# A change to a kernel

A Trainium2 kernel in raw Bass. Each change is traced through the code before it is run; then its result is given, and at the end why.

## The inputs

From the reference program:

~~~python
kernel_name = 'mk_decoder_preln_d1_seqx_r2_241b6b'
~~~

The reference program's inputs, by name, type and shape:

~~~text
x: float32 [8, 224, 512]
ctx_1024: float32 [8, 750, 512]
L0_attn_mask: int32 [2, 1024]
L0_attn_q_w: float32 [512, 512]
L0_attn_q_b: float32 [512]
L0_attn_k_w: float32 [512, 512]
L0_attn_k_b: float32 [512]
L0_attn_v_w: float32 [512, 512]
L0_attn_v_b: float32 [512]
L0_attn_out_w: float32 [512, 512]
L0_attn_out_b: float32 [512]
L0_xattn_Wq: float32 [512, 512]
L0_xattn_bq: float32 [512]
L0_xattn_Wkv: float32 [512, 1024]
L0_xattn_bkv: float32 [1024]
L0_xattn_Wo: float32 [512, 512]
L0_xattn_bo: float32 [512]
L0_ffn_Wr: float32 [8, 512]
L0_ffn_br: float32 [8]
L0_ffn_Wl1: float32 [8, 512, 2048]
L0_ffn_bl1: float32 [8, 2048]
L0_ffn_Wl2: float32 [8, 1024, 512]
L0_ffn_bl2: float32 [8, 512]
L0_ffn_biases_N: float32 [8]
~~~

## The kernel

This version passes the check below. Parts that the changes do not touch are left out, as marked.

~~~python
from contextlib import ExitStack
import numpy as np
import concourse.bass as bass
from concourse import mybir
F32 = mybir.dt.float32
F32R = mybir.dt.float32r
I32 = mybir.dt.int32
U32 = mybir.dt.uint32
ALU = mybir.AluOpType
ACT = mybir.ActivationFunctionType
AX = mybir.AxisListType
P = 128
BANK = 512
B, S, D = 8, 224, 512
# ... lines 15 to 25 left out
DMA = 16
# ... lines 27 to 30 left out
def as_f32(ap):
    return ap.bitcast(F32)
def slope(h):
    return float(np.float32(2.0 ** (-8.0 * (h + 1) / HEADS)))
class Core:
# ... lines 36 to 46 left out
    def sb(self, name, shape, dt=F32):
        return self.stack.enter_context(self.nc.sbuf_tensor(name, shape, dt))
    def bank(self, name):
        return self.stack.enter_context(self.nc.psum_tensor(name, [P, BANK], F32))
    def sem(self, name):
        self.sems.append(self.nc.alloc_semaphore(name=name))
        return self.sems[-1]
def linear_phase(nc, sems, tag, *, src, rows, tiles, chunks, ident, weights, stats_ln,
# ... lines 55 to 63 left out
    with Core(nc, sems) as c:
# ... lines 65 to 125 left out
        def rows_of(dram, ch):
            return dram[bass.ds(ch * N, N), :].rearrange(by_row, p=rows)
# ... lines 128 to 130 left out
        def run(step):
            def body(engine):
                with engine.Fori(0, chunks // 2 - 1) as i:
# ... lines 134 to 142 left out
        with nc.Block() as block:
            @block.gpsimd
            def _(pool):
                def load(ch, j):
# ... lines 147 to 155 left out
                    if out_proj:
                        for part in range(2):
                            pool.dma_start(as_f32(o_split[:, j, part, :, :]),
                                           out_proj[2][part].rearrange("(k p) t -> p k t", p=P)[:, :, bass.ds(ch * N, N)]).then_inc(o_loaded[j], DMA)
# ... lines 160 to 163 left out
            def _(sp):
                for i, n in enumerate(names):
# ... lines 166 to 168 left out
                    if i == 0:
# ... lines 170 to 172 left out
                        if v_out:
                            sp.dma_start(v_bias[:, :], v_out[1].partition_broadcast(P)).then_inc(bias_loaded, DMA)
                        if out_proj:
                            sp.dma_start(out_bias[:, :], out_proj[1].partition_broadcast(P)).then_inc(bias_loaded, DMA)
                        if router:
                            sp.dma_start(r_bias[:, :], router[1].partition_broadcast(P)).then_inc(bias_loaded, DMA)
# ... lines 179 to 192 left out
                def step(ch, i, j, more):
# ... lines 194 to 196 left out
                    for q, (_, _, _, dram) in enumerate(transposed):
                        for m in range(KT):
# ... lines 199 to 201 left out
                            for part, tile in enumerate((t_hi, t_lo)):
                                sp.dma_start(dram[m, part, :, bass.ds(ch * N, N)], as_f32(tile[:, j, q, m, :])).then_inc(stored[j], DMA)
# ... lines 204 to 219 left out
            def _(pe):
# ... lines 221 to 240 left out
                def products(out, pairs):
                    for q, (a_hi, a_lo, b_hi, b_lo) in enumerate(pairs):
                        pe.matmul(out, a_hi, b_hi, start=(q == 0), stop=False)
                        pe.matmul(out, a_hi, b_lo, start=False, stop=False)
                        last = pe.matmul(out, a_lo, b_hi, start=False, stop=(q == len(pairs) - 1))
# ... lines 246 to 255 left out
                def turn(ch, i, j):
                    for k in range(KT):
                        pe.wait_ge(t_free, ch * KT + NWU + k + 1)
                        for t in range(tiles):
                            if stats_ln:
                                if k == 0:
                                    pe.wait_ge(h_ready, ch * tiles + t + 1 + AHEAD)
                                x_t = h[:, t, P * k:P * k + P]
                            else:
                                if k == 0 and t == 0:
                                    pe.wait_ge(x_loaded[j], (i + 1) * n_parts * DMA)
                                x_t = x_in[:, j, t, P * k:P * k + P]
                            last = pe.transpose(t_bank[(NWU + k) % 2][:, rows * t:rows * t + rows], x_t, ident[0:rows, 0:rows])
                        last.then_inc(t_ready, 1)
                def step(ch, i, j, more):
# ... lines 271 to 282 left out
                    if more and not router:
                        turn(ch + 1, i1, j1)
# ... lines 285 to 292 left out
                    if router:
# ... lines 294 to 300 left out
                        if more:
                            turn(ch + 1, i1, j1)
# ... lines 303 to 305 left out
                turn(0, 0, 0)
                run(step)(pe)
            @block.scalar
            def _(act):
# ... lines 310 to 329 left out
                def turn(ch, j):
                    for k in range(KT):
                        act.wait_ge(t_ready, ch * KT + NWU + k + 1)
                        act.activation((hT_f if router else hT_hi)[:, j, k, :], t_bank[(NWU + k) % 2][:, 0:N], ACT.Copy).then_inc(hi_ready, 1)
                def step(ch, i, j, more):
# ... lines 335 to 345 left out
                    if more:
                        turn(ch + 1, 1 - j)
                root(0)
                turn(0, 0)
                run(step)(act)
            @block.vector
            def _(dve):
# ... lines 353 to 356 left out
                for i, n in enumerate(names):
                    for k in range(KT):
# ... lines 359 to 361 left out
                        dve.scalar_tensor_tensor(w_lo[n][:, k, :], raw, weights[n][2], as_f32(w_hi[n][:, k, :]),
                                                 ALU.mult, ALU.subtract).then_inc(t_free, 1)
# ... lines 364 to 378 left out
                def normalise(ch, i, j):
# ... lines 380 to 398 left out
                    for t in range(tiles):
                        dve.tensor_scalar(h[:, t, :], x[:, j, t, :], mv[:, t, 0:1], rstd[:, t:t + 1],
                                          ALU.subtract, ALU.mult).then_inc(h_ready, 1)
                def turn(ch, j):
                    for k in range(KT):
                        dve.wait_ge(hi_ready, ch * KT + NWU + k + 1)
                        if router:
                            dve.sem_inc(t_free, 1)
                        else:
                            dve.tensor_tensor(hT_lo[:, j, k, :], t_bank[(NWU + k) % 2][:, 0:N], as_f32(hT_hi[:, j, k, :]), ALU.subtract).then_inc(t_free, 1)
                def step(ch, i, j, more):
# ... lines 410 to 416 left out
                    for q in range(n_t):
                        for m in range(KT):
                            dve.wait_ge(ohi_ready, ch * (n_t * KT) + q * KT + m + 1)
                            dve.scalar_tensor_tensor(t_lo[:, j, q, m, :], o_bank[k % OUT][:, 0:N], b_col[:, q, m:m + 1], as_f32(t_hi[:, j, q, m, :]),
                                                     ALU.add, ALU.subtract).then_inc(out_free, 1)
                            k += 1
                    if more and not router:
                        turn(ch + 1, j1)
# ... lines 425 to 431 left out
                    if more and router:
                        turn(ch + 1, j1)
# ... lines 434 to 437 left out
                turn(0, 0)
# ... lines 439 to 448 left out
def attention_phase(nc, sems, tag, *, q, k, v, oT, keys, key_rows, ident, alibi):
# ... lines 450 to 459 left out
    with Core(nc, sems) as c:
# ... lines 461 to 519 left out
        def later(r, i, n):
# ... lines 521 to 523 left out
        def run(engine, step, peeled=1):
            with engine.Fori(0, ROUNDS - peeled) as r:
# ... lines 526 to 530 left out
        with nc.Block() as block:
            @block.gpsimd
            def _(pool):
# ... lines 534 to 577 left out
                def reset(s, i):
# ... lines 579 to 581 left out
                    pool.memset(as_f32(q_st[96:100, i, :, :]), 0.0).then_inc(reset_done, 1)
                    pool.wait_ge(reset_done, s + 1 + SLOTS)
                def split(s, r, i):
# ... lines 585 to 590 left out
                    pool.tensor_tensor(o_split[:, w, 1, :], o_f[:, :], as_f32(o_split[:, w, 0, :]), ALU.subtract).then_inc(osplit_ready, 1)
# ... lines 592 to 595 left out
                def step(s, r, i, more):
                    if more(1):
                        weigh(s + 1, later(r, i, 1)[1])
# ... lines 599 to 602 left out
            def _(sp):
                def load_qk(rnd, i):
                    b, g = batch_of(rnd, i), i % GROUPS
                    for r, (q_part, k_part) in enumerate(zip(QUERY_PARTS, KEY_PARTS)):
                        rows = slice(DH * r, DH * r + DH)
                        sp.dma_start(as_f32(q_st[rows, i, :, :]), q[g, q_part, :, bass.ds(b * S, S)]
                                     .rearrange("(h p) t -> p h t", p=DH)).then_inc(qk_loaded[i], DMA)
                        sp.dma_start(as_f32(k_st[rows, i, :, :]), k[g, k_part, :, bass.ds(b * keys, keys)]
                                     .rearrange("(h p) t -> p h t", p=DH)).then_inc(qk_loaded[i], DMA)
                def load_v(r, i):
                    b, g = batch_of(r, i), i % GROUPS
                    tiles = v[bass.ds(b * keys, keys), P * g:P * g + P].rearrange("(t p) d -> p t d", p=key_rows)
# ... lines 615 to 620 left out
                def step(s, r, i, more):
                    b, g = batch_of(r, i), i % GROUPS
                    if more(SLOTS + 1):
                        reload_qk(s + 1, *later(r, i, 1))
# ... lines 625 to 630 left out
                    sp.dma_start(oT[:, P * g:P * g + P, bass.ds(b * S, S)].rearrange("r p t -> p r t"),
                                 as_f32(o_split[:, i % 2, :, :])).then_inc(o_stored[i % 2], DMA)
# ... lines 633 to 642 left out
            def _(pe):
# ... lines 644 to 721 left out
                def step(s, r, i, more):
                    scores(s + 1, more(1) and later(r, i, 1), s + 3, more(3) and later(r, i, 3), more(2))
# ... lines 724 to 742 left out
            def _(act):
# ... lines 744 to 756 left out
                def step(s, r, i, more):
                    if more(1):
                        exps(s + 1, later(r, i, 1)[1], lambda: more(2) and minus_max(s + 2, later(r, i, 2)[1]))
                    if more(3) and alibi:
                        minus_max(s + 3, later(r, i, 3)[1])
# ... lines 762 to 780 left out
            def _(dve):
                def constants():
                    n = 0
                    dve.wait_ge(grid_ready, 2)
                    for g in range(GROUPS):
# ... lines 786 to 795 left out
                        dve.scalar_tensor_tensor(q_st[96:K2, g, :, :], as_f32(q_lin_hi[96:K2, :, :]), is_lo[96:K2, :], q_lin[96:K2, :, :],
                                                 ALU.mult, ALU.add).then_inc(dstep, 1)
                        for hd in range(4 * g, 4 * g + 4, 2):
                            dve.tensor_tensor(d_lo[:, hd // 2, :], d_f[:, hd % 4 // 2, :], as_f32(d_hi[:, hd, :]), ALU.subtract).then_inc(dstep, 1)
# ... lines 800 to 841 left out
def middle_phase(nc, sems, *, x, ctx, weights, biases, q1, k1, v1, k2, v2, q2, x1, ident):
# ... lines 843 to 895 left out
    with Core(nc, sems) as c:
# ... lines 897 to 976 left out
        turn = c.sem("m_turn")
        with nc.Block() as block:
            @block.sync
            def _(sp):
                def load_qk(s):
                    b, g, i = s // GROUPS, s % GROUPS, s % SLOTS
                    if s >= SLOTS:
                        sp.wait_ge(st_ready, 4 * (s - SLOTS + 1))
                        sp.sem_inc(turn, 1)
                    for r, (q_part, k_part) in enumerate(zip(QUERY_PARTS, KEY_PARTS)):
                        rows = slice(DH * r, DH * r + DH)
                        for tile, dram, part in ((q_st, q1, q_part), (k_st, k1, k_part)):
                            sp.dma_start(as_f32(tile[rows, i, :, :]), dram[g, part, :, S * b:S * b + S]
                                         .rearrange("(h p) t -> p h t", p=DH)).then_inc(qk_loaded[i], DMA)
                def load_v(s):
                    b, g, i = s // GROUPS, s % GROUPS, s % SLOTS
                    if s >= SLOTS:
                        sp.wait_ge(pv_done, s - SLOTS + 1)
                        sp.sem_inc(turn, 1)
# ... lines 996 to 999 left out
                def store_unit(n):
                    ch, m = unit_of(n)
                    sp.wait_ge(o_free, prod_at["ctx", ch, m] + 1)
                    sp.sem_inc(turn, 1)
                    if m < KT:
                        i = (ch * KT + m) % RING
                        for part, tile in enumerate((kt_hi, kt_lo)):
                            sp.dma_start(k2[m, part, :, CN * ch:CN * ch + CN], as_f32(tile[:, i, :])).then_inc(k_stored[i], DMA)
# ... lines 1008 to 1012 left out
                def store_x1(b):
                    sp.wait_ge(o_free, prod_at["out", b, 1] + 1)
                    sp.sem_inc(turn, 1)
                    sp.dma_start(x1[S * b:S * b + S, :].rearrange(rows2, p=QR), x_new[:, :, :]).then_inc(x1_stored, DMA)
                def store_q(b):
                    for m in range(KT):
                        sp.wait_ge(o_free, prod_at["q", b, m] + 1)
                        sp.sem_inc(turn, 1)
                        for part, tile in enumerate((qt_hi, qt_lo)):
                            sp.dma_start(q2[m, part, :, S * b:S * b + S], as_f32(tile[:, m, :])).then_inc(q_stored[m], DMA)
# ... lines 1023 to 1030 left out
                sp.dma_start(v_bias[:, :], biases["wv"].partition_broadcast(P)).then_inc(bias_loaded, DMA)
                sp.dma_start(out_bias[:, :], biases["wo"].partition_broadcast(P)).then_inc(bias_loaded, DMA)
                load_v(1)
                for s in range(STEPS):
                    if s + 2 < STEPS:
                        load_qk(s + 2)
                    if s == 0:
                        sp.wait_ge(w_ready["wk"], KT)
                        sp.sem_inc(turn, 1)
                        load_w("wo", 0)
                    if s == 2:
                        sp.wait_ge(w_ready["wv"], KT)
                        sp.sem_inc(turn, 1)
# ... lines 1044 to 1062 left out
            def _(pool):
                def load_ctx(ch):
                    if ch:
                        pool.wait_ge(t_ready, turn_at["ctx", ch - 1, KT - 1] + 1)
                        pool.sem_inc(turn, 1)
# ... lines 1068 to 1070 left out
                def load_x(b):
                    if b:
                        pool.wait_ge(t_ready, turn_at["h", b - 1, KT - 1] + 1)
                        pool.sem_inc(turn, 1)
# ... lines 1075 to 1079 left out
                def split_o(s):
# ... lines 1081 to 1086 left out
                    pool.tensor_tensor(o_split[:, 1, g, :], o_f[:, :], as_f32(o_split[:, 0, g, :]), ALU.subtract).then_inc(osplit_ready, 1)
                def split_wv():
                    for kk in range(KT):
                        pool.wait_ge(whi_ready["wv"], kk + 1)
                        pool.tensor_tensor(w_lo["wv"][:, kk, :], w_raw[:, 1, kk, :], as_f32(w_hi["wv"][:, kk, :]), ALU.subtract).then_inc(w_ready["wv"], 1)
# ... lines 1092 to 1118 left out
            def _(pe):
                def products(out, pairs):
                    for n, (a_hi, a_lo, b_hi, b_lo) in enumerate(pairs):
                        pe.matmul(out, a_hi, b_hi, start=(n == 0), stop=False)
                        pe.matmul(out, a_hi, b_lo, start=False, stop=False)
                        last = pe.matmul(out, a_lo, b_hi, start=False, stop=(n == len(pairs) - 1))
# ... lines 1125 to 1352 left out
            def _(dve):
                def split_w(n, at, scale):
                    for kk in range(KT):
                        dve.wait_ge(whi_ready[n], kk + 1)
                        dve.scalar_tensor_tensor(w_lo[n][:, kk, :], w_raw[:, at, kk, :], scale, as_f32(w_hi[n][:, kk, :]),
                                                 ALU.mult, ALU.subtract).then_inc(w_ready[n], 1)
                def turned_lo(key, lo, hi, width):
                    n = turn_at[key]
                    dve.wait_ge(thi_ready, split_at[key] + 1)
                    dve.tensor_tensor(lo, t_bank[n % 2][:, 0:width], as_f32(hi), ALU.subtract).then_inc(t_split, 1)
                def unit_done(n):
                    ch, m = unit_of(n)
                    u = prod_at["ctx", ch, m]
                    if m < KT:
                        i = (ch * KT + m) % RING
                        dve.wait_ge(ohi_ready, hi_at["ctx", ch, m] + 1)
                        dve.scalar_tensor_tensor(kt_lo[:, i, :], o_bank[u % 2][:, 0:CN], b_col[:, 0, m:m + 1], as_f32(kt_hi[:, i, :]),
                                                 ALU.add, ALU.subtract).then_inc(o_free, 1)
# ... lines 1371 to 1406 left out
                def hidden(b):
# ... lines 1408 to 1410 left out
                    for t in range(2):
                        dve.tensor_scalar(xh[:, t, :], x_new[:, t, :], mv[:, t, 0:1], rstd[:, t:t + 1], ALU.subtract, ALU.mult).then_inc(h_ready, 1)
# ... lines 1413 to 1415 left out
                def queries_lo(b):
                    for m in range(KT):
                        u = prod_at["q", b, m]
                        dve.wait_ge(ohi_ready, hi_at["q", b, m] + 1)
                        dve.scalar_tensor_tensor(qt_lo[:, m, :], o_bank[u % 2][:, 0:S], b_col[:, 1, m:m + 1], as_f32(qt_hi[:, m, :]),
                                                 ALU.add, ALU.subtract).then_inc(o_free, 1)
# ... lines 1422 to 1461 left out
EXPERTS, HID = 8, 1024
# ... lines 1463 to 1465 left out
MOE_STEPS = -(-((2 * TOK + EXPERTS * (STEP_ROWS - 1)) // STEP_ROWS) // 2) * 2
PAIRS_AT = 2 * MOE_STEPS + 1
FETCHED = MOE_STEPS + 2
HCH = 4
HC = HID // HCH
def moe_phase(nc, sems, *, score, biases, h, w1, w2, b1, b2, ident, out):
    TE = [QR, TILES, EXPERTS]
    HT = HC // P
    COLS = 3
    with Core(nc, sems) as c:
        w1_raw = c.sb("e_w1_raw", [P, HCH, KT, 2, HC])
        w2_raw = c.sb("e_w2_raw", [P, HCH, HT, D])
        w1_hi = c.sb("e_w1_hi", [P, HCH, KT, 2, HC], F32R)
        w1_lo = [c.sb("e_w1_lo0", [P, KT, 2, HC], F32R)]
        w2_hi = c.sb("e_w2_hi", [P, HCH, HT, D], F32R)
        w2_lo = c.sb("e_w2_lo", [P, HCH, HT, D], F32R)
        step_table = c.sb("e_step_table", [1, PAIRS_AT + 1], I32)
# ... lines 1483 to 1489 left out
        b1_row = c.sb("e_b1_row", [P, 2, 2, HID])
        b2_row = c.sb("e_b2_row", [P, 2, D])
        y_sb = c.sb("e_y_sb", [P, 2, D])
        zeros = c.sb("e_zeros", [P, D])
        with ExitStack() as tables:
            z = tables.enter_context(nc.sbuf_tensor("d_z", TE, F32))
            bias = tables.enter_context(nc.sbuf_tensor("d_bias", [QR, EXPERTS], F32))
# ... lines 1497 to 1503 left out
            before = tables.enter_context(nc.sbuf_tensor("d_before", [QR, TILES + 1, EXPERTS], F32))
# ... lines 1505 to 1518 left out
            iota_m = tables.enter_context(nc.sbuf_tensor("d_iota_m", [P, EXPERTS, MOST_STEPS], F32))
            over = tables.enter_context(nc.sbuf_tensor("d_over", [P, EXPERTS, MOST_STEPS], F32))
            n_steps = tables.enter_context(nc.sbuf_tensor("d_n_steps", [P, EXPERTS], F32))
            begin = tables.enter_context(nc.sbuf_tensor("d_begin", [P, EXPERTS + 1], F32))
            lower = tables.enter_context(nc.sbuf_tensor("d_lower", [P, EXPERTS + 1, EXPERTS], F32))
            steps_before = tables.enter_context(nc.sbuf_tensor("d_steps_before", [P, EXPERTS + 1, EXPERTS], F32))
            row = tables.enter_context(nc.sbuf_tensor("d_row", TE, F32))
            slot_f = tables.enter_context(nc.sbuf_tensor("d_slot_f", [QR, 2, TILES], F32))
            iota_s = tables.enter_context(nc.sbuf_tensor("d_iota_s", [1, MOE_STEPS, EXPERTS], F32))
            past = tables.enter_context(nc.sbuf_tensor("d_past", [1, MOE_STEPS, EXPERTS], F32))
            expert_f = tables.enter_context(nc.sbuf_tensor("d_expert_f", [1, MOE_STEPS], F32))
            expert_of = tables.enter_context(nc.sbuf_tensor("d_expert_of", [1, MOE_STEPS], F32))
# ... lines 1531 to 1542 left out
        w1_lo += [c.sb(f"e_w1_lo{q}", [P, KT, 2, HC], F32R) for q in range(1, HCH)]
        xT_hi = c.sb("e_xT_hi", [P, 2, KT, P], F32R)
        xT_lo = c.sb("e_xT_lo", [P, 2, KT, P], F32R)
        u_sb = c.sb("e_u_sb", [P, 2, 2, HC])
        gate = c.sb("e_gate", [P, 2, HC])
        g_sb = c.sb("e_g_sb", [P, 2, HC])
        g_hi = c.sb("e_g_hi", [P, 2, HT, P], F32R)
        g_lo = c.sb("e_g_lo", [P, 2, HT, P], F32R)
        t_bank = [c.bank(f"e_t_bank{i}") for i in range(2)]
        u_bank = [c.bank(f"e_u_bank{i}") for i in range(2)]
        g_bank = [c.bank(f"e_g_bank{i}") for i in range(2)]
        y_bank = [c.bank(f"e_y_bank{i}") for i in range(2)]
        rank, total, tokens = u_bank[0], u_bank[1], y_bank[0]
        loaded = c.sem("d_loaded")
        consts, consts2 = c.sem("d_consts"), c.sem("d_consts2")
        chain = c.sem("d_chain")
        exp_in, exp_out = c.sem("d_exp_in"), c.sem("d_exp_out")
# ... lines 1560 to 1566 stand in the diff
        w1hi_ready = c.sem("e_w1hi_ready")
        w1_ready = c.sem("e_w1_ready")
        w2hi_ready = c.sem("e_w2hi_ready")
        w2_ready = c.sem("e_w2_ready")
        up_ready = c.sem("e_up_ready")
        u_free = c.sem("e_u_free")
        gate_ready = c.sem("e_gate_ready")
        g_done = c.sem("e_g_done")
        gT_ready = c.sem("e_gT_ready")
        ghi_ready = c.sem("e_ghi_ready")
        glo_ready = c.sem("e_glo_ready")
        down_done = c.sem("e_down_done")
        y_ready = c.sem("e_y_ready")
        y_stored = [c.sem(f"e_y_stored{i}") for i in range(2)]
        slot_turn = c.sem("e_slot_turn")
        x_row_ready, fetch_turn = c.sem("e_x_row_ready"), c.sem("e_fetch_turn")
        own_ready = c.sem("e_own_ready")
        y_row_ready, yw_ready = c.sem("e_y_row_ready"), c.sem("e_yw_ready")
        table_ready, rows_ready = c.sem("e_table_ready"), c.sem("e_rows_ready")
        w1_loaded = [c.sem(f"e_w1_loaded{i}") for i in range(HCH)]
        w2_loaded = [c.sem(f"e_w2_loaded{i}") for i in range(HCH)]
        zeros_ready = c.sem("e_zeros_ready")
        zeros_stored = c.sem("e_zeros_stored")
        def ahead(st, q, n):
            return (st + (q + n) // HCH, (q + n) % HCH)
        def use(i, j, n):
            return i + (j + n) // 2 + 1
        def pairs_of(engine):
# ... lines 1595 to 1600 stand in the diff
                with engine.If(i < pairs):
                    for j in range(2):
                        step(i * 2 + j, i, j)
        with nc.Block() as block:
            @block.sync
            def _(sp):
                def load_w1(expert, q):
                    for half in range(2):
                        sp.dma_start(w1_raw[:, q, :, half, :], w1[bass.ds(expert, 1), :, HID * half + HC * q:HID * half + HC * q + HC]
                                     .rearrange("o (k p) n -> p (o k) n", p=P)).then_inc(w1_loaded[q], DMA)
                def load_w2(expert, q):
                    sp.dma_start(w2_raw[:, q, :, :], w2[bass.ds(expert, 1), HC * q:HC * q + HC, :]
                                 .rearrange("o (t p) d -> p (o t) d", p=P)).then_inc(w2_loaded[q], DMA)
                def w1_slot(st, q):
                    sp.wait_ge(w1_ready, st * HCH + q + 1)
                    sp.sem_inc(slot_turn, 1)
                def w2_slot(st, q):
                    sp.wait_ge(w2_ready, st * HCH + q + 1)
                    sp.sem_inc(slot_turn, 1)
                def load(st, expert):
                    for q in range(HCH):
                        w1_slot(st, q)
                        load_w1(expert, q)
                        w2_slot(st, q)
                        load_w2(expert, q)
                def keep(st):
                    for q in range(HCH):
                        w1_slot(st, q)
# ... lines 1629 to 1639 stand in the diff
                    expert = expert_of(st + 1)
                    other = is_other(sp, st + 1)
                    with sp.If(other > 0):
# ... lines 1643 to 1649 stand in the diff
                    load_w1(0, q)
                    load_w2(0, q)
                    if q == 0:
                        sp.wait_ge(zeros_ready, 1)
# ... lines 1654 to 1660 stand in the diff
                    with sp.If(i < pairs):
                        for j in range(2):
                            step(i * 2 + j, j)
                for j in range(2):
                    sp.wait_ge(y_stored[j], (pairs + 1) * DMA)
                    sp.sem_inc(slot_turn, 1)
            @block.tensor
            def _(pe):
                def turn(st, slot, uses):
                    pe.wait_ge(x_loaded[slot], uses * DMA)
                    pe.wait_ge(t_free, st + 1)
                    for k in range(KT):
                        last = pe.transpose(t_bank[slot][:, P * k:P * k + P], x_in[:, slot, P * k:P * k + P], ident[:, :])
                    last.then_inc(t_ready, 1)
                def up(st, q, slot):
                    pe.wait_ge(w1_ready, st * HCH + q + HCH + 1)
# ... lines 1677 to 1680 left out
                    for k in range(KT):
                        w_h, w_l = (w.rearrange("p h n -> p (h n)") for w in (w1_hi[:, q, k, :, :], w1_lo[q][:, k, :, :]))
                        pe.matmul(out, xT_hi[:, slot, k, :], w_h, start=(k == 0), stop=False)
                        pe.matmul(out, xT_hi[:, slot, k, :], w_l, start=False, stop=False)
                        last = pe.matmul(out, xT_lo[:, slot, k, :], w_h, start=False, stop=(k == KT - 1))
# ... lines 1686 to 1692 left out
                def down(st, q, slot):
                    pe.wait_ge(w2_ready, st * HCH + q + HCH + 1)
                    pe.wait_ge(glo_ready, st * HCH + q + 3)
                    if q == 0:
                        pe.wait_ge(y_ready, st + 1)
                    for t in range(HT):
                        first, end = q == 0 and t == 0, q == HCH - 1 and t == HT - 1
                        pe.matmul(y_bank[slot][:, :], g_hi[:, q % 2, t, :], w2_hi[:, q, t, :], start=first, stop=False)
                        pe.matmul(y_bank[slot][:, :], g_hi[:, q % 2, t, :], w2_lo[:, q, t, :], start=False, stop=False)
                        last = pe.matmul(y_bank[slot][:, :], g_lo[:, q % 2, t, :], w2_hi[:, q, t, :], start=False, stop=end)
                    last.then_inc(down_done, 1)
                def step(st, i, j):
                    turn(st + 1, 1 - j, use(i, j, 1))
# ... lines 1706 to 1719 left out
                pe.matmul(total[:, 0:EXPERTS], ones[:, :], before[:, TILES, :], start=True, stop=True).then_inc(rank_ready, 1)
# ... lines 1721 to 1726 left out
                turn(0, 0, 1)
# ... lines 1728 to 1733 left out
            def _(act):
                def turn(st, slot):
                    act.wait_ge(t_ready, st + 2)
                    act.activation(xT_hi[:, slot, :, :], t_bank[slot][:, :].rearrange("p (k n) -> p k n", k=KT), ACT.Copy).then_inc(xhi_ready, 1)
                def silu(st, q):
                    act.wait_ge(g_done, st * HCH + q + 1)
                    act.wait_ge(u_free, st * HCH + q + 3)
                    act.activation(gate[:, q % 2, :], u_sb[:, q % 2, 0, :], ACT.Silu).then_inc(gate_ready, 1)
                def gated_hi(st, q):
                    act.wait_ge(gT_ready, st * HCH + q + 3)
                    act.wait_ge(down_done, st * HCH + q + HCH - 1)
                    act.activation(g_hi[:, q % 2, :, :], g_bank[q % 2][:, 0:HC].rearrange("p (t n) -> p t n", t=HT), ACT.Copy).then_inc(ghi_ready, 1)
                def split_w1(st, q):
                    act.wait_ge(w1_loaded[q], (st + 1) * (2 * DMA))
                    act.wait_ge(up_ready, st * HCH + q + 1)
                    act.activation(w1_hi[:, q, :, :, :], w1_raw[:, q, :, :, :], ACT.Copy).then_inc(w1hi_ready, 1)
                def split_w2(st, q):
                    act.wait_ge(w2_loaded[q], (st + 1) * DMA)
                    act.wait_ge(down_done, st * HCH + q + 1)
                    act.activation(w2_hi[:, q, :, :], w2_raw[:, q, :, :], ACT.Copy).then_inc(w2hi_ready, 1)
# ... lines 1754 to 1761 stand in the diff
                            split_w1(st + 1, q)
                            silu(*ahead(st, q, 2))
                            if q:
                                split_w2(st + 1, q - 1)
                            if q == HCH - 1:
                                split_w2(st + 1, q)
                        with act.Else():
                            pass_on(w1hi_ready, st + 1, q)
                            silu(*ahead(st, q, 2))
                            if q:
                                pass_on(w2hi_ready, st + 1, q - 1)
                            if q == HCH - 1:
# ... lines 1774 to 1782 stand in the diff
                    split_w1(0, q)
                    split_w2(0, q)
                turn(0, 0)
                silu(0, 0)
# ... lines 1787 to 1793 stand in the diff
                    pool.wait_ge(w2hi_ready, st * HCH + q + 1)
                    pool.tensor_tensor(w2_lo[:, q, :, :], w2_raw[:, q, :, :], as_f32(w2_hi[:, q, :, :]),
                                       ALU.subtract).then_inc(w2_ready, 1)
                def fetch(st, slot):
                    pool.tensor_copy(x_row[:, slot:slot + 1], row_of[:, bass.ds(st, 1)]).then_inc(x_row_ready, 1)
                    pool.wait_ge(x_row_ready, st + 1)
                    pool.sem_inc(fetch_turn, 1)
                    pool.indirect_dma_start(x_in[:, slot, :], None, h,
                                            bass.IndirectOffsetOnAxis(ap=x_row[:, slot:slot + 1], axis=0)).then_inc(x_loaded[slot], DMA)
                def add_rows(st, i, j):
                    pool.wait_ge(yw_ready, st + 1)
                    pool.wait_ge(y_row_ready, st * 2 + 2)
                    pool.wait_ge(y_stored[1 - j], (i + 1 + j) * DMA)
                    pool.sem_inc(fetch_turn, 1)
                    pool.indirect_dma_start(out, bass.IndirectOffsetOnAxis(ap=y_row[:, j:j + 1], axis=0), y_sb[:, j, :], None,
                                            compute_op=ALU.add).then_inc(y_stored[j], DMA)
                def step(st, i, j):
                    pool.wait_ge(t_ready, st + 2)
                    pool.sem_inc(fetch_turn, 1)
                    fetch(st + 2, j)
                    pool.wait_ge(y_stored[j], (i + 1) * DMA)
                    pool.sem_inc(fetch_turn, 1)
                    pool.tensor_copy(y_row[:, j:j + 1], row_of[:, bass.ds(st, 1)]).then_inc(y_row_ready, 1)
                    pool.tensor_copy(y_weight[:, j:j + 1], weight_of[:, bass.ds(st, 1)]).then_inc(y_row_ready, 1)
                    other = is_other(pool, st + 1)
                    with pool.If(other > 0):
                        for q in range(HCH):
                            split_w2(st + 1, q)
# ... lines 1822 to 1833 left out
                pool.iota(iota_e[:, :, :], pattern=[[0, TILES], [1, EXPERTS]], base=0, channel_multiplier=0,
                          allow_small_or_imprecise_dtypes=True).then_inc(consts, 1)
                pool.iota(iota_m[:, :, :], pattern=[[0, EXPERTS], [STEP_ROWS, MOST_STEPS]], base=0, channel_multiplier=0,
# ... lines 1837 to 1839 left out
                pool.wait_ge(consts, 6)
                pool.affine_select(out=lower[:, :, :], in_=lower[:, :, :], compare_op=ALU.is_gt, fill=0.0, base=0,
                                   pattern=[[1, EXPERTS + 1], [-1, EXPERTS]], channel_multiplier=0).then_inc(consts, 1)
                pool.memset(zeros[:, :], 0.0).then_inc(zeros_ready, 1)
                pool.iota(iota_s[:, :, :], pattern=[[1, MOE_STEPS], [0, EXPERTS]], base=0, channel_multiplier=0,
                          allow_small_or_imprecise_dtypes=True).then_inc(consts2, 1)
                pool.iota(iota_lane[:, :], pattern=[[1, STEP_ROWS]], base=0, channel_multiplier=0,
                          allow_small_or_imprecise_dtypes=True).then_inc(consts2, 1)
                pool.iota(iota_step[:, :], pattern=[[1, FETCHED]], base=0, channel_multiplier=0,
                          allow_small_or_imprecise_dtypes=True).then_inc(consts2, 1)
                pool.iota(token[:, :, :], pattern=[[0, 2], [QR, TILES]], base=-TOK, channel_multiplier=1,
                          allow_small_or_imprecise_dtypes=True).then_inc(consts2, 1)
                pool.iota(own_row[:, :], pattern=[[0, 1]], base=TOK, channel_multiplier=1,
                          allow_small_or_imprecise_dtypes=True).then_inc(consts2, 1)
                pool.sem_inc(w2_ready, HCH)
# ... lines 1855 to 1868 stand in the diff
                        pool.wait_ge(y_stored[0], DMA)
# ... lines 1870 to 1876 stand in the diff
                run(pool, step)
                pairs = pairs_of(pool)
                for j in range(2):
                    pool.wait_ge(x_loaded[j], (pairs + 1) * DMA)
                    pool.sem_inc(fetch_turn, 1)
            @block.vector
            def _(dve):
                def turn(st, slot):
                    dve.wait_ge(xhi_ready, st + 1)
                    dve.tensor_tensor(xT_lo[:, slot, :, :], t_bank[slot][:, :].rearrange("p (k n) -> p k n", k=KT),
                                      as_f32(xT_hi[:, slot, :, :]), ALU.subtract).then_inc(t_free, 1)
                def split_w1(st, q):
                    dve.wait_ge(w1hi_ready, st * HCH + q + 1)
                    dve.tensor_tensor(w1_lo[q][:, :, :, :], w1_raw[:, q, :, :, :], as_f32(w1_hi[:, q, :, :, :]),
# ... lines 1891 to 1897 stand in the diff
                def multiply(st, q):
                    dve.wait_ge(gate_ready, st * HCH + q + 1)
                    dve.wait_ge(gT_ready, st * HCH + q + 1)
                    dve.tensor_tensor(g_sb[:, q % 2, :], gate[:, q % 2, :], u_sb[:, q % 2, 1, :], ALU.mult).then_inc(g_done, 1)
                def gated_lo(st, q):
                    dve.wait_ge(ghi_ready, st * HCH + q + 1)
                    dve.tensor_tensor(g_lo[:, q % 2, :, :], g_bank[q % 2][:, 0:HC].rearrange("p (t n) -> p t n", t=HT),
                                      as_f32(g_hi[:, q % 2, :, :]), ALU.subtract).then_inc(glo_ready, 1)
                def step(st, i, j):
                    other = is_other(dve, st + 1)
                    for q in range(HCH):
                        n = (q + 2) // HCH
                        add_bias(*ahead(st, q, 2), (j + n) % 2, use(i, j, n))
                        gated_lo(*ahead(st, q, 1))
                        multiply(*ahead(st, q, 2))
                        with dve.If(other > 0):
                            split_w1(st + 1, q)
                        with dve.Else():
                            dve.wait_ge(w1hi_ready, (st + 1) * HCH + q + 1)
                            dve.wait_ge(w1_ready, (st + 1) * HCH + q + HCH)
                            dve.sem_inc(w1_ready, 1)
                        if q == 0:
# ... lines 1920 to 1925 stand in the diff
                dve.sem_inc(u_free, 2)
                dve.sem_inc(g_done, 2)
                dve.sem_inc(glo_ready, 2)
                dve.sem_inc(y_ready, 2)
                done = [0]
                def then(instruction):
                    done[0] += 1
                    instruction.then_inc(chain, 1)
                    dve.wait_ge(chain, done[0])
                def over_e(a):
                    return a.unsqueeze(2).broadcast_to(TE)
                def over_t(a):
                    return a.unsqueeze(1).broadcast_to(TE)
                dve.wait_ge(loaded, 2 * DMA)
                dve.wait_ge(consts, 7)
                then(dve.tensor_reduce(zmax[:, :], z[:, :, :], AX.X, ALU.max))
                dve.tensor_tensor(zs[:, :, :], z[:, :, :], over_e(zmax[:, :]), ALU.subtract).then_inc(exp_in, 1)
# ... lines 1943 to 1969 left out
                dve.tensor_copy(vals[:, :, :, 1], as_f32(weight_hi[:, :, :]))
                then(dve.tensor_tensor(vals[:, :, :, 2], weight[:, :, :], as_f32(weight_hi[:, :, :]), ALU.subtract))
                dve.wait_ge(rank_ready, 1)
                then(dve.tensor_tensor(over[:, :, :], total[:, 0:EXPERTS].unsqueeze(2).broadcast_to([P, EXPERTS, MOST_STEPS]), iota_m[:, :, :], ALU.is_gt))
                then(dve.tensor_reduce(n_steps[:, :], over[:, :, :], AX.X, ALU.add))
                then(dve.tensor_scalar(n_steps[:, 0:1], n_steps[:, 0:1], 1.0, None, ALU.max))
                then(dve.tensor_tensor(steps_before[:, :, :], n_steps[:, :].unsqueeze(1).broadcast_to([P, EXPERTS + 1, EXPERTS]), lower[:, :, :], ALU.mult))
                then(dve.tensor_reduce(begin[:, :], steps_before[:, :, :], AX.X, ALU.add))
                then(dve.scalar_tensor_tensor(row[:, :, :], over_t(begin[0:QR, 0:EXPERTS]), float(STEP_ROWS),
                                              rank[0:QR, 0:P].rearrange("p (t e) -> p t e", e=EXPERTS), ALU.mult, ALU.add))
# ... lines 1980 to 1987 left out
                then(dve.tensor_tensor(vals[:, :, :, 0], token[:, :, :], lane_f[:, :, :], ALU.subtract))
# ... lines 1989 to 1993 left out
                                      lane_f[:, j, :].unsqueeze(2).broadcast_to(LANES), ALU.is_equal).then_inc(places_ready, 1)
                    dve.tensor_tensor(at_slot[:, j, :, :, :], at_step[:, j, :, :].unsqueeze(2).broadcast_to(VALS_OF),
                                      vals[:, j, :, :].unsqueeze(3).broadcast_to(VALS_OF), ALU.mult).then_inc(places_ready, 1)
                SE = [1, MOE_STEPS, EXPERTS]
                then(dve.tensor_tensor(past[:, :, :], iota_s[:, :, :], begin[0:1, 1:EXPERTS + 1].unsqueeze(1).broadcast_to(SE), ALU.is_ge))
                then(dve.tensor_reduce(expert_f[:, :], past[:, :, :], AX.X, ALU.add))
                then(dve.tensor_scalar(expert_of[:, :], expert_f[:, :], float(EXPERTS - 1), None, ALU.min))
                dve.tensor_copy(step_table[:, 0:MOE_STEPS], expert_of[:, :])
                dve.memset(step_table[:, MOE_STEPS:MOE_STEPS + 1], 1)
                then(dve.memset(step_table[:, 2 * MOE_STEPS:PAIRS_AT], 0))
                then(dve.tensor_tensor(step_table[:, MOE_STEPS + 1:2 * MOE_STEPS], expert_of[:, 1:MOE_STEPS], expert_of[:, 0:MOE_STEPS - 1], ALU.not_equal))
                then(dve.tensor_scalar(pairs_i[:, :], begin[0:1, EXPERTS:EXPERTS + 1], 1.0, None, ALU.add))
                then(dve.tensor_scalar(step_table[:, PAIRS_AT:PAIRS_AT + 1], pairs_i[:, :], 1, None, ALU.logical_shift_right))
                dve.sem_inc(table_ready, 1)
                dve.wait_ge(tokens_ready, 1)
# ... lines 2009 to 2018 stand in the diff
                add_bias(0, 1, 0, 1)
                multiply(0, 1)
                run(dve, step)
INPUTS = ["x", "ctx_1024"] + ["L0_attn_" + n for n in ("q_w", "q_b", "k_w", "k_b", "v_w", "v_b", "out_w", "out_b")] + \
         ["L0_xattn_" + n for n in ("Wq", "bq", "Wkv", "bkv", "Wo", "bo")] + \
         ["L0_ffn_" + n for n in ("Wr", "br", "Wl1", "bl1", "Wl2", "bl2", "biases_N")]
def build(nc, d, out):
    def scratch(name, shape):
        return nc.dram_tensor(name, shape, F32, kind="Internal").ap()
    flat = "b s d -> (b s) d"
    x, ctx = d["x"].rearrange(flat), d["ctx_1024"].rearrange(flat)
    q1, k1, q2 = (scratch(n, [GROUPS, 2, P, TOK]) for n in ("q1", "k1", "q2"))
    k2, v2 = scratch("k2", [GROUPS, 2, P, B * CTX]), scratch("v2", [B * CTX, D])
    oT2 = scratch("oT2", [2, D, TOK])
    v1, x1 = (scratch(n, [TOK, D]) for n in ("v1", "x1"))
    h = scratch("h_moe", [TOK + STEP_ROWS, D])
    score = scratch("score", [TOK, EXPERTS])
    a, c, f = "L0_attn_", "L0_xattn_", "L0_ffn_"
    token_tiles = dict(rows=QR, tiles=4, chunks=TOK // QR // 4)
    with ExitStack() as sems:
# ... lines 2039 to 2052 left out
        moe_phase(nc, sems, score=score, biases=d[f + "biases_N"], h=h, ident=ident, out=out,
                  w1=d[f + "Wl1"], w2=d[f + "Wl2"], b1=d[f + "bl1"], b2=d[f + "bl2"])
# ... lines 2055 to 2064 left out
~~~

## The check

Each version is built for the chip and then run in the instruction-level simulator with its race detector on. The run must end, and the outputs must be finite and agree with the reference within bounds. A version can fail by a data race, a semaphore race, a deadlock, NaN or inf, wrong values, a read of memory that it has not written, or a refusal by the build. The simulator fills memory that was never written with NaN and refuses most reads of bytes that still belong to an earlier tile.

## Change 1, to the kernel above

~~~diff
--- before.py
+++ after.py
@@ -1560,7 +1560,8 @@
         mask_ready, rank_ready = c.sem("d_mask_ready"), c.sem("d_rank_ready")
         places_ready, tokens_ready = c.sem("d_places_ready"), c.sem("d_tokens_ready")
         x_loaded = [c.sem(f"e_x_loaded{i}") for i in range(2)]
-        b_loaded = [c.sem(f"e_b_loaded{i}") for i in range(2)]
+        b1_loaded = [c.sem(f"e_b1_loaded{i}") for i in range(2)]
+        b2_loaded = [c.sem(f"e_b2_loaded{i}") for i in range(2)]
         t_ready = c.sem("e_t_ready")
         xhi_ready = c.sem("e_xhi_ready")
         t_free = c.sem("e_t_free")
@@ -1595,6 +1596,10 @@
             return engine.value_load(step_table[0:1, PAIRS_AT:PAIRS_AT + 1], min_val=1, max_val=MOE_STEPS // 2)
         def is_other(engine, st):
             return engine.value_load(step_table[0:1, bass.ds(st + MOE_STEPS, 1)], min_val=0, max_val=1)
+        def load_b1(engine, expert, slot):
+            engine.dma_start(b1_row[:, slot, :, :], b1[bass.ds(expert, 1), :].rearrange("o (h n) -> (o h) n", h=2).partition_broadcast(P)).then_inc(b1_loaded[slot], DMA)
+        def load_b2(engine, expert, slot):
+            engine.dma_start(b2_row[:, slot, :], b2[bass.ds(expert, 1), :].rearrange("o d -> (o d)").partition_broadcast(P)).then_inc(b2_loaded[slot], DMA)
         def run(engine, step):
             pairs = pairs_of(engine)
             with engine.Fori(0, MOE_STEPS // 2) as i:
@@ -1629,11 +1634,6 @@
                         sp.sem_inc(w1_loaded[q], 2 * DMA)
                         w2_slot(st, q)
                         sp.sem_inc(w2_loaded[q], DMA)
-                def load_biases(st, expert, j):
-                    sp.wait_ge(y_ready, st + 1)
-                    sp.sem_inc(slot_turn, 1)
-                    sp.dma_start(b1_row[:, j, :, :], b1[bass.ds(expert, 1), :].rearrange("o (h n) -> (o h) n", h=2).partition_broadcast(P)).then_inc(b_loaded[j], DMA)
-                    sp.dma_start(b2_row[:, j, :], b2[bass.ds(expert, 1), :].rearrange("o d -> (o d)").partition_broadcast(P)).then_inc(b_loaded[j], DMA)
                 def expert_of(st):
                     return sp.value_load(step_table[0:1, bass.ds(st, 1)], min_val=0, max_val=EXPERTS - 1)
                 def step(st, j):
@@ -1643,7 +1643,6 @@
                         load(st + 1, expert)
                     with sp.Else():
                         keep(st + 1)
-                    load_biases(st + 1, expert, 1 - j)
                 sp.dma_start(z[:, :, :], score.rearrange("(t p) e -> p t e", p=QR)).then_inc(loaded, DMA)
                 sp.dma_start(bias[:, :], biases.partition_broadcast(QR)).then_inc(loaded, DMA)
                 for q in range(HCH):
@@ -1654,7 +1653,8 @@
                         sp.sem_inc(slot_turn, 1)
                         for rows in (h, out):
                             sp.dma_start(rows[TOK:TOK + STEP_ROWS, :], zeros[:, :]).then_inc(zeros_stored, DMA)
-                        load_biases(0, 0, 0)
+                        load_b1(sp, 0, 0)
+                        load_b2(sp, 0, 0)
                 sp.wait_ge(table_ready, 1)
                 pairs = pairs_of(sp)
                 with sp.Fori(0, MOE_STEPS // 2) as i:
@@ -1754,8 +1754,11 @@
                 def pass_on(ready, st, q):
                     act.wait_ge(ready, st * HCH + q)
                     act.sem_inc(ready, 1)
+                def expert_of(st):
+                    return act.value_load(step_table[0:1, bass.ds(st, 1)], min_val=0, max_val=EXPERTS - 1)
                 def step(st, i, j):
                     other = is_other(act, st + 1)
+                    later = expert_of(st + 2)
                     for q in range(HCH):
                         gated_hi(*ahead(st, q, 1))
                         with act.If(other > 0):
@@ -1774,9 +1777,12 @@
                                 pass_on(w2hi_ready, st + 1, q)
                         if q == 0:
                             turn(st + 1, 1 - j)
+                        if q == 1:
+                            load_b1(act, later, j)
                     act.wait_ge(y_ready, st + 3)
                     act.wait_ge(y_row_ready, st * 2 + 2)
                     act.activation(y_sb[:, j, :], y_sb[:, j, :], ACT.Copy, scale=y_weight[:, j:j + 1]).then_inc(yw_ready, 1)
+                    load_b2(act, later, j)
                 act.wait_ge(exp_in, 1)
                 act.activation(e[:, :, :], zs[:, :, :], ACT.Exp).then_inc(exp_out, 1)
                 for q in range(HCH):
@@ -1787,7 +1793,16 @@
                 gated_hi(0, 0)
                 silu(0, 1)
                 act.wait_ge(table_ready, 1)
+                second = expert_of(1)
+                load_b1(act, second, 1)
+                load_b2(act, second, 1)
                 run(act, step)
+                pairs = pairs_of(act)
+                for j in range(2):
+                    act.wait_ge(b1_loaded[j], (pairs + 1) * DMA)
+                    act.sem_inc(slot_turn, 1)
+                    act.wait_ge(b2_loaded[j], (pairs + 1) * DMA)
+                    act.sem_inc(slot_turn, 1)
             @block.gpsimd
             def _(pool):
                 def split_w2(st, q):
@@ -1855,14 +1870,7 @@
                 for j in range(2):
                     pool.wait_ge(consts2, 5)
                     pool.tensor_copy(y_row[:, j:j + 1], own_row[:, :]).then_inc(own_ready, 1)
-                pool.wait_ge(w1hi_ready, 1)
-                pool.tensor_tensor(w1_lo[0][:, :, :, :], w1_raw[:, 0, :, :, :], as_f32(w1_hi[:, 0, :, :, :]), ALU.subtract).then_inc(w1_ready, 1)
-                for q in range(2):
-                    split_w2(0, q)
-                pool.wait_ge(rows_ready, 1)
                 pool.wait_ge(zeros_stored, 2 * DMA)
-                fetch(0, 0)
-                fetch(1, 1)
                 pool.wait_ge(own_ready, 2)
                 for j in range(2):
                     if j:
@@ -1870,7 +1878,10 @@
                     pool.sem_inc(fetch_turn, 1)
                     pool.indirect_dma_start(out, bass.IndirectOffsetOnAxis(ap=y_row[:, j:j + 1], axis=0), zeros[:, :], None,
                                             compute_op=ALU.add).then_inc(y_stored[j], DMA)
-                for q in range(2, HCH):
+                pool.wait_ge(rows_ready, 1)
+                fetch(0, 0)
+                fetch(1, 1)
+                for q in range(HCH):
                     split_w2(0, q)
                 pool.wait_ge(rows_ready, 2)
                 pool.wait_ge(table_ready, 1)
@@ -1891,7 +1902,7 @@
                                       ALU.subtract).then_inc(w1_ready, 1)
                 def add_bias(st, q, slot, uses):
                     if q == 0:
-                        dve.wait_ge(b_loaded[slot], uses * (2 * DMA))
+                        dve.wait_ge(b1_loaded[slot], uses * DMA)
                     dve.wait_ge(up_ready, st * HCH + q + HCH + 1)
                     dve.tensor_tensor(u_sb[:, q % 2, :, :], u_bank[q % 2][:, :].rearrange("p (h n) -> p h n", h=2),
                                       b1_row[:, slot, :, HC * q:HC * q + HC], ALU.add).then_inc(u_free, 1)
@@ -1920,6 +1931,7 @@
                             turn(st + 1, 1 - j)
                     dve.wait_ge(down_done, (st + 2) * HCH)
                     dve.wait_ge(y_stored[j], (i + 1) * DMA)
+                    dve.wait_ge(b2_loaded[j], (i + 1) * DMA)
                     dve.tensor_tensor(y_sb[:, j, :], y_bank[j][:, :], b2_row[:, j, :], ALU.add).then_inc(y_ready, 1)
                 dve.sem_inc(t_free, 2)
                 dve.sem_inc(w1_ready, HCH)
@@ -2009,10 +2021,10 @@
                 dve.tensor_scalar(row_of[:, :], tokens[:, 0:FETCHED], own_row[:, :], None, ALU.add).then_inc(rows_ready, 1)
                 then(dve.tensor_copy(weight_of[:, :], tokens[:, FETCHED:2 * FETCHED]))
                 dve.tensor_tensor(weight_of[:, :], weight_of[:, :], tokens[:, 2 * FETCHED:3 * FETCHED], ALU.add).then_inc(rows_ready, 1)
-                dve.wait_ge(w1_ready, HCH + 1)
-                for q in range(1, HCH):
+                for q in range(HCH):
                     split_w1(0, q)
-                turn(0, 0)
+                    if q == 1:
+                        turn(0, 0)
                 add_bias(0, 0, 0, 1)
                 multiply(0, 0)
                 gated_lo(0, 0)
~~~

### Trace

1. Hunks in order.
 - Semaphores: `b_loaded` becomes `b1_loaded` and `b2_loaded`, two each.
 - Shared helpers `load_b1` and `load_b2` write `b1_row[:, slot]` and `b2_row[:, slot]` with one DMA each.
 - sync loses `load_biases` (with its `y_ready` wait) and its call in `step`; it keeps only the first load into slot 0.
 - scalar gains `expert_of`, `later = expert_of(st + 2)`, `load_b1(act, later, j)` at q == 1, `load_b2(act, later, j)` after the y scaling, a prologue load of expert_of(1) into slot 1, and final waits.
 - gpsimd loses its split of `w1_lo[0]`; the fetches move behind the two zero scatters, and all four `split_w2` follow them.
 - vector: `add_bias` waits on `b1_loaded`, the y add waits on `b2_loaded`, and the prologue splits all four w1 chunks with `turn(0, 0)` after q == 1.

2. Can the new b1 load overwrite a row still being read? Vector reads slot j for step st in `add_bias(st, 0..3)`; the last of these, `(st, 3)`, is `ahead(st, 1, 2)` in its own step st. `u_free` starts at 2 and gains one per add_bias, so after (st, 3) it is 4st+6. Scalar at q == 1 runs `silu(st, 3)`, which waits `u_free` >= 4st+3+3 = 4st+6. This stands in both branches of the If, and `load_b1` comes after them. For st=0: 6; for st=5: 26. The add has completed, since the increment is attached to it. The load is behind the wait by exactly the right count.

3. Can the b2 load overwrite its row? Vector reads `b2_row[:, j]` in the y add, then increments `y_ready`, which starts at 2, giving st+3 after step st. Scalar waits `y_ready, st + 3` before the activation, and `load_b2` follows. st=0: 3; st=1: 4. Protected by that line.

4. Does a scalar DMA really stay behind those waits? The Trainium skill ("DMA: Bandwidth & Descriptors") says that a semaphore wait belonging to a DMA is taken on the issuing sequencer before dispatch. Here `wait_ge` is an instruction of its own on the scalar queue ahead of the activation, so the DMA behind it is not issued until the value is seen. The DMAs do not read the activation's output, so its completion does not matter. Unlike the sync and gpsimd loads, no `sem_inc` stands directly before these DMAs; an activation, or the branch merge, does. That leaves a small doubt, but the printed waits order the accesses.

5. Are the load counts right? Slot 0 of b1: sync brings 16, scalar in step 0 makes 32, step 2 makes 48. Slot 1: prologue 16, step 1 makes 32. Vector needs `uses * DMA`: (0,0) uses 1, slot 0; step 1 (i=0, j=0, n=1) uses 0+0+1=1, slot 1; step 2 (i=0, j=1, n=1) uses 2, slot 0, so 32. Step 3 (i=1, j=0, n=1) uses 2, slot 1, so 32. Steps 2 and 3 are met by the load two steps earlier, (0,0) and step 1 by the prologue loads. For b2, the wait is (i+1)*16: step 0 16, step 1 16, step 2 32 from the load at the end of step 0.

6. Can two DMAs on one semaphore mix, now that sync and scalar both raise slot 0? The second b1 load comes after `add_bias(0, 3)`, and `add_bias(0, 0)` already waited for 16. The second b2 load comes after the y add of step 0, which waited for 16. So at most one DMA per semaphore is in flight, and the full 16 has landed before the next. Splitting the old joint semaphore is what makes this true. No ambiguous wait.

7. What does `expert_of(st + 2)` read at the end? With M = MOE_STEPS, st=M-2 reads index M, set by `memset(..., 1)`. st=M-1 reads index M+1, the first other-flag, 0 or 1. Both are written before `table_ready`, lie inside a table of 2M+2 entries, and satisfy 0..7. The extra rows loaded are never used. Prologue `expert_of(1)` stands after `act.wait_ge(table_ready, 1)`.

8. Final waits: slot 0 gets 1 from sync plus one per pair; slot 1 gets 1 from the prologue plus one per pair. `(pairs + 1) * DMA` matches for b1 and b2. `slot_turn` is now raised by two engines, but no printed line waits on it.

9. What else did the removed sync wait on `y_ready` hold? Sync still takes `w1_slot` and `w2_slot` before every raw load or pass-on. For load (1, 0) it needs w1_ready >= 5: initial 4 plus `split_w1(0, 0)`. The w1_hi copy is before that split through `w1hi_ready`. w2 likewise takes w2_ready >= 5 from gpsimd. The first bias load goes into rows with no earlier reader in this phase, so its lost wait matters to nothing. Sync runs further ahead without touching a busy buffer.

10. w1 prologue: vector waits `w1hi_ready` 1..4 and raises `w1_ready` from 4 to 8. PE `up(0, 0)` needs 5, `up(0, 3)` needs 8. Vector's Else at st=0, q=0 waits for (0+1)*4+0+4 = 8, reached. `w1_lo[1..3]` are allocated after the table stack and may reuse table bytes; vector writes them only after `tokens_ready` and its own table work, as do the splits in the old text. `w1_lo[0]` is allocated before the tables. `rank` and `total` are u_bank 0 and 1: PE's first up now waits for a vector split that follows the reads of both, a stricter order.

11. Start-up cycle? Vector `turn(0, 0)` needs `xhi_ready` 1, from scalar `turn(0, 0)`, after scalar's eight splits. Those need loads from sync and the starting values of `up_ready` and `down_done` (lines left out). Scalar's turn needs t_ready 2, from PE, which needs `x_loaded[0]` and t_free >= 1 (initial 2). `x_loaded[0]` needs gpsimd's fetch, behind zeros_stored 32, own_ready 2, `y_stored[0]` 16 and rows_ready 1. Zeros come from sync after `zeros_ready`, set early by gpsimd; rows_ready 1 is raised by vector before its splits. Gpsimd's `split_w2` then needs only scalar's `w2hi_ready`. No edge returns to vector's turn or later. The line that could delay, the wait for `y_stored[0]`, is met by a DMA already issued.

12. Do the fetches still see written rows? `h[TOK:]` is zeroed before `zeros_stored` reaches 32, still waited on before both fetches. The scatters read `zeros` after the same wait and `y_row` after `own_ready` 2. The second scatter waits for the first, as the accumulate rule demands for repeated bytes.

13. Legality: scalar may issue plain HWDGE DMAs; these are fp32 to fp32 with no accumulate. SBUF does not grow; two more semaphores are allocated, and the total over phases is not printed.

14. Weighing: every new wait and count closes. The riskiest access is scalar's `load_b1(act, later, j)` against vector's reads of `b1_row[:, j]`, closed by `act.wait_ge(u_free, st * HCH + q + 3)` at q=3. Remaining doubt lies in the race detector's view of DMAs behind an activation, and in the left-out lines. The forecast is a pass.

Verdict before the run: it passes the check (chance of passing: 80 in 100).

### Result

The version passed the check. It also gave the right result on a Trainium2 chip.

## Why change 1 passed

A near version failed with a semaphore race:

~~~text
SemaphoreRace: Pool (I-14042) clears semaphore 114:e_b1_loaded1 from 288 to 0 but is not ordered after these increments of it, which may then land after it:
  Activation (I-13097) (incremented it to 288)
~~~

From that version to this one:

~~~diff
--- before.py
+++ after.py
@@ -1798,4 +1798,10 @@
                 load_b2(act, second, 1)
                 run(act, step)
+                pairs = pairs_of(act)
+                for j in range(2):
+                    act.wait_ge(b1_loaded[j], (pairs + 1) * DMA)
+                    act.sem_inc(slot_turn, 1)
+                    act.wait_ge(b2_loaded[j], (pairs + 1) * DMA)
+                    act.sem_inc(slot_turn, 1)
             @block.gpsimd
             def _(pool):
~~~

The weakest place is the end of the phase. Scalar loads two steps ahead, so its last loads have no consumer to wait for them.

The message gives 288 = 18 × 16. With one prologue load and one load per pair into slot 1, that makes pairs = 17. In the last step (i=16, j=1), `load_b1(act, later, j)` brings `b1_loaded[1]` to 288. Vector's last wait on that semaphore is at i=16, j=0, with uses 17, or 272. Slot 0 of b1 is waited for at 288 by `add_bias` in the last step. Both b2 semaphores are waited for only up to 17 × 16 = 272.

The near version lacks the final waits, so Pool's clear of `e_b1_loaded1` from 288 to 0 is not ordered after Activation's increment. `act.wait_ge(b1_loaded[j], (pairs + 1) * DMA)` and its b2 twin make Scalar see those increments before it leaves the block.

The rule comes from the message: a clear must be ordered after every earlier increment. The DMA skill page adds that only the full count means that the data has landed. Before the change, loads ran one step ahead, and `dve.wait_ge(b_loaded[slot], uses * (2 * DMA))` covered the last one.

The trace in hindsight. The forecast was right. Step 8 comes closest to the deciding place: it checks that the final counts match, but never says that without these waits the last increments race with the clear. Step 14 calls the b1 row overwrite the riskiest access; the near version's run shows the unwaited last increment instead.
Step 7, "The extra rows loaded are never used": the row loaded in the second-to-last step is read by `add_bias(*ahead(st, q, 2), ...)` at q=2 and 3 of the last step; only its result goes unused.
Step 9, "before every raw load": the four prologue pairs `load_w1(0, q)` and `load_w2(0, q)` take no slot wait.
Step 11 rests on left-out starting values. The result settles that start-up and the doubt of step 4 about scalar DMAs, in simulator and chip run.

To carry over. When loads on a raw Bass queue are moved further ahead of their use, count for each slot's semaphore the last increment and the highest value that anything waits for. Any excess must be ordered before the clear of the semaphore; here a final wait does it.
